# Four pre-normalised graph attention and gated graph layers over batch pairs

A Trainium2 kernel in Tile, and a series of changes to it. Each change is traced through the code, then its result is given.

Each pair of batch elements runs as a generator through four layers: eight-head masked attention, a single-head graph attention, `NL` gated GRU steps (the check's `ggw` has `NL` = 3) and a four-head graph attention. The loop at the end interleaves at most three pairs, and each `yield` hands the turn to the next pair. `const` holds the weights, `prep` holds set-up tiles and is closed before `work` and `small` open, `io` holds four `x` and four `adj` tiles, and `psum` has four two-bank tiles. TensorE multiplies and transposes into PSUM, VectorE and ScalarE evacuate, and GpSimd does SBUF-only arithmetic. Dependencies between tile accesses and the slots of each tag order the work.

## The inputs

The reference program's inputs, by name, type and shape:

~~~text
x: float32 [64, 256, 256]
adj: int32 [64, 256, 256]
L0_gnn_Wq: float32 [256, 256]
L0_gnn_Wk: float32 [256, 256]
L0_gnn_Wv: float32 [256, 256]
L0_gnn_Wo: float32 [256, 256]
L0_gnn_bo: float32 [256]
L1_gnn_W: float32 [256, 256]
L1_gnn_a: float32 [512, 1]
L2_gnn_weight: float32 [3, 256, 256]
L2_gnn_w_ih: float32 [768, 256]
L2_gnn_w_hh: float32 [768, 256]
L2_gnn_b_ih: float32 [768]
L2_gnn_b_hh: float32 [768]
L3_gnn_W: float32 [256, 256]
L3_gnn_b: float32 [256]
L3_gnn_a: float32 [4, 128]
~~~

## The kernel

This version passes the check below.

~~~python
import math
from contextlib import ExitStack
import concourse.bass as bass
import concourse.tile as tile
from concourse import mybir
from concourse.masks import make_identity
from concourse._compat import with_exitstack
FP = mybir.dt.float32
I32 = mybir.dt.int32
AF = mybir.ActivationFunctionType
ALU = mybir.AluOpType
AX = mybir.AxisListType
P = 128
EPS = 1e-5
BIG = 3.0e38
FILL0 = -1.0e9
FILL = -9.0e15
ALPHA = 0.2
@with_exitstack
def tile_adj_preln_d4(
    ctx: ExitStack,
    tc: tile.TileContext,
    x: bass.AP,
    adj: bass.AP,
    wq: bass.AP,
    wk: bass.AP,
    wv: bass.AP,
    wo: bass.AP,
    bo: bass.AP,
    w1: bass.AP,
    a1: bass.AP,
    ggw: bass.AP,
    w_ih: bass.AP,
    w_hh: bass.AP,
    b_ih: bass.AP,
    b_hh: bass.AP,
    w3: bass.AP,
    b3: bass.AP,
    a3: bass.AP,
    out: bass.AP,
):
    nc = tc.nc
    B, N, D = x.shape
    NL = ggw.shape[0]
    H0, H3 = 8, a3.shape[0]
    D0, C3 = D // H0, D // H3
    assert N == 2 * P and D == 2 * P and B % 2 == 0 and H0 == 8 and H3 == 4
    T = 4
    N2 = 2 * N
    SCALE = 1.0 / math.sqrt(D0)
    const = ctx.enter_context(tc.tile_pool(name="const", bufs=1))
    io = ctx.enter_context(tc.tile_pool(name="io", bufs=4))
    psum = ctx.enter_context(tc.tile_pool(name="psum", bufs=4, space=bass.MemoryType.PSUM))
    def bank2(name):
        return psum.tile([P, 2, 512], FP, tag="ps", name=name)
    def flat(ap):
        return ap.rearrange("p a b -> p (a b)")
    mm = nc.tensor.matmul
    def loads(p):
        xt = io.tile([P, T, D], FP, tag="x", name=f"x_{p}")
        at = io.tile([P, T, N], I32, tag="adj", name=f"adj_{p}")
        nc.sync.dma_start(xt, x[2 * p : 2 * p + 2].rearrange("g (c p) d -> p (g c) d", p=P))
        nc.sync.dma_start(at, adj[2 * p : 2 * p + 2].rearrange("g (c p) d -> p (g c) d", p=P))
        return xt, at
    loaded = {0: loads(0)}
    ident = const.tile([P, P], FP, name="ident")
    make_identity(nc, ident)
    mhalf = const.tile([P, T], FP, name="mhalf")
    nc.vector.memset(mhalf, -0.5)
    def load_w(name, w):
        t = const.tile([P, w.shape[0] // P, w.shape[1]], FP, name=name)
        nc.sync.dma_start(t, w.rearrange("(k p) o -> p k o", p=P))
        return t
    wq_sb = load_w("wq_sb", wq)
    wk_sb = load_w("wk_sb", wk)
    wv_sb = load_w("wv_sb", wv)
    wo_sb = load_w("wo_sb", wo)
    gg_sb = const.tile([P, NL, 2, D], FP, name="gg_sb")
    for l in range(NL):
        nc.sync.dma_start(gg_sb[:, l], ggw[l].rearrange("(k p) o -> p k o", p=P))
    def row_bcast(dst, vec):
        n = vec.shape[0]
        nc.sync.dma_start(
            dst, bass.AP(tensor=vec.tensor, offset=vec.offset, ap=[[0, P], [1, n]])
        )
    bo_bc = const.tile([P, D], FP, name="bo_bc")
    row_bcast(bo_bc, bo)
    w1a = const.tile([P, 2, D + 1], FP, name="w1a")
    nc.sync.dma_start(w1a[:, :, 0:D], w1.rearrange("(k p) o -> p k o", p=P))
    wa1_bc = const.tile([P, 2, P], FP, name="wa1_bc")
    w3a = const.tile([P, 2, D + H3], FP, name="w3a")
    wdst_bc = const.tile([P, 2, H3, P], FP, name="wdst_bc")
    b3a_bc = const.tile([P, D + H3], FP, name="b3a_bc")
    row_bcast(b3a_bc[:, 0:D], b3)
    wihT = const.tile([P, 2, 3 * D], FP, name="wihT")
    whhT = const.tile([P, 2, 3 * D], FP, name="whhT")
    brz = const.tile([P, 4], FP, name="brz")
    bih_sb = const.tile([P, 6], FP, name="bih_sb")
    bhh_sb = const.tile([P, 6], FP, name="bhh_sb")
    nc.sync.dma_start(bih_sb, b_ih.rearrange("(k p) -> p k", p=P))
    nc.sync.dma_start(bhh_sb, b_hh.rearrange("(k p) -> p k", p=P))
    with tc.tile_pool(name="prep", bufs=1) as prep:
        def transposed(dst, src, rows):
            n = rows // P
            for k in range(2):
                for o in range(0, n, 4):
                    m = min(4, n - o)
                    ps = bank2(f"tw_{k}_{o}")
                    for i in range(m):
                        nc.tensor.transpose(
                            ps[:, 0, i * P : (i + 1) * P],
                            src[:, o + i, k * P : (k + 1) * P],
                            ident,
                        )
                    nc.vector.tensor_copy(dst[:, k, o * P : (o + m) * P], ps[:, 0, 0 : m * P])
        for w, wT, nm in ((w_ih, wihT, "wih_sb"), (w_hh, whhT, "whh_sb")):
            t = prep.tile([P, 6, D], FP, tag="wg", bufs=2, name=nm)
            nc.sync.dma_start(t, w.rearrange("(k p) d -> p k d", p=P))
            transposed(wT, t, 3 * D)
        nc.vector.tensor_add(brz, bih_sb[:, 0:4], bhh_sb[:, 0:4])
        nc.vector.tensor_scalar_mul(brz, brz, 0.5)
        w1T = prep.tile([P, 2, D], FP, name="w1T")
        transposed(w1T, w1a, D)
        a1_sb = prep.tile([P, 2, 2], FP, name="a1_sb")
        nc.sync.dma_start(a1_sb.rearrange("p w k -> p (w k)"), a1.rearrange("(c p) e -> p (c e)", p=P))
        for f in range(2):
            ps = bank2(f"wa_{f}")
            for k in range(2):
                mm(ps[:, 0, 0:2], w1T[:, k, f * P : (f + 1) * P], a1_sb[:, :, k], start=k == 0, stop=k == 1)
            wa = prep.tile([P, 2], FP, tag="wa", bufs=2, name=f"wa_sb_{f}")
            nc.vector.tensor_copy(wa, ps[:, 0, 0:2])
            nc.vector.tensor_copy(wa1_bc[:, f, :], wa[:, 0:1].to_broadcast([P, P]))
            nc.vector.tensor_copy(w1a[:, f, D : D + 1], wa[:, 1:2])
        w3_sb = prep.tile([P, 2, D], FP, name="w3_sb")
        nc.sync.dma_start(w3_sb, w3.rearrange("(k p) o -> p k o", p=P))
        transposed(w3a, w3_sb, D)
        blk = prep.tile([P, 2, 2, H3], FP, name="blk")
        nc.vector.memset(blk, 0.0)
        for h in range(H3):
            r0 = (h * C3) % P
            for w in range(2):
                nc.sync.dma_start(
                    blk[r0 : r0 + C3, h * C3 // P, w, h : h + 1],
                    a3[h : h + 1, w * C3 : (w + 1) * C3].rearrange("o c -> c o"),
                )
        for f in range(2):
            ps = bank2(f"w3s_{f}")
            for k in range(2):
                mm(
                    ps[:, 0, 0 : 2 * H3],
                    w3_sb[:, k, f * P : (f + 1) * P],
                    blk[:, k].rearrange("p w h -> p (w h)"),
                    start=k == 0,
                    stop=k == 1,
                )
            nc.vector.tensor_copy(w3a[:, f, D : D + H3], ps[:, 0, 0:H3])
            ws = prep.tile([P, H3], FP, tag="ws", bufs=2, name=f"ws_{f}")
            nc.vector.tensor_copy(ws, ps[:, 0, H3 : 2 * H3])
            nc.vector.tensor_copy(wdst_bc[:, f], ws.unsqueeze(2).to_broadcast([P, H3, P]))
        b3_sb = prep.tile([P, 2], FP, name="b3_sb")
        nc.sync.dma_start(b3_sb, b3.rearrange("(k p) -> p k", p=P))
        b3_w = prep.tile([P, 2, P], FP, name="b3_w")
        nc.vector.tensor_copy(b3_w, b3_sb.unsqueeze(2).to_broadcast([P, 2, P]))
        blk_s = prep.tile([P, 2, H3], FP, name="blk_s")
        nc.vector.tensor_add(blk_s, blk[:, :, 0, :], blk[:, :, 1, :])
        ps = bank2("b3s")
        for k in range(2):
            mm(ps[:, 0, 0:H3], b3_w[:, k, :], blk_s[:, k, :], start=k == 0, stop=k == 1)
        nc.vector.tensor_copy(b3a_bc[:, D : D + H3], ps[:, 0, 0:H3])
    work = ctx.enter_context(tc.tile_pool(name="work", bufs=2))
    small = ctx.enter_context(tc.tile_pool(name="small", bufs=4))
    def w4(name):
        return work.tile([P, T, D], FP, tag="w4", bufs=17, name=name)
    def w4T(name):
        return w4(name).rearrange("p (a b) d -> p a (b d)", a=2)
    def w8(name):
        return work.tile([P, H0, N], FP, tag="w8", bufs=4, name=name)
    def mask(name):
        return work.tile([P, T, N], FP, tag="mask", bufs=2, name=name)
    def norm_relu_T(xt, nm):
        st = small.tile([P, T, 6], FP, tag="st", name=f"st_{nm}")
        mv = small.tile([P, T, 2], FP, tag="mv", name=f"mv_{nm}")
        for t in range(T):
            nc.vector.bn_stats(st[:, t, :], xt[:, t, :])
        for t in range(T):
            nc.vector.bn_aggr(mv[:, t, :], st[:, t, :])
        rs = small.tile([P, T], FP, tag="rs", name=f"rs_{nm}")
        nc.gpsimd.tensor_scalar_add(rs, mv[:, :, 1], EPS)
        nc.gpsimd.tensor_tensor(rs, rs, mhalf, ALU.pow)
        xn = w4(f"xn_{nm}")
        for t in range(T):
            nc.vector.tensor_scalar(
                xn[:, t, :], xt[:, t, :], mv[:, t, 0:1], rs[:, t : t + 1], ALU.subtract, ALU.mult
            )
        yield
        ps = bank2(f"psn_{nm}")
        for k in range(2):
            for t in range(T):
                nc.tensor.transpose(ps[:, k, t * P : (t + 1) * P], xn[:, t, k * P : (k + 1) * P], ident)
        hT = work.tile([P, 2, N2], FP, tag="hT", bufs=4, name=f"hT_{nm}")
        nc.scalar.activation(hT, ps, AF.Relu)
        return hT
    def token_mm(rhs, hT, ps4):
        for t in range(T):
            for k in range(2):
                mm(ps4[t], hT[:, k, t * P : (t + 1) * P], rhs[:, k, :], start=k == 0, stop=k == 1)
    def token_ps(name):
        ps = bank2(name)
        v = ps.rearrange("p a (b d) -> p (a b) d", d=D)
        return v, [v[:, t, :] for t in range(T)]
    def exp_rows(e, n, zs, nm):
        mx = small.tile([P, n], FP, tag=f"mx{n}", name=f"mx_{nm}")
        nc.vector.tensor_reduce(mx, e, AX.X, ALU.max, negate=True)
        for i in range(n):
            nc.scalar.activation(
                e[:, i, :], e[:, i, :], AF.Exp, bias=mx[:, i : i + 1], accum_out=zs[:, i : i + 1]
            )
    def layer0(xt, at, p):
        mb0 = mask(f"mb0_{p}")
        nc.vector.tensor_scalar(mb0, at, 0.0, BIG, ALU.is_gt, ALU.mult)
        nc.gpsimd.tensor_scalar_add(mb0, mb0, FILL0)
        hT = yield from norm_relu_T(xt, f"0_{p}")
        nc.gpsimd.tensor_add(xt, xt, bo_bc.unsqueeze(1).to_broadcast([P, T, D]))
        yield
        qk = []
        for w, nm in ((wq_sb, "q"), (wk_sb, "k")):
            ps = bank2(f"ps{nm}_{p}")
            for o in range(2):
                for k in range(2):
                    mm(ps[:, o, :], w[:, k, o * P : (o + 1) * P], hT[:, k, :], start=k == 0, stop=k == 1)
            t = w4T(f"{nm}T_{p}")
            nc.scalar.copy(t, ps)
            qk.append(t)
        qT, kT = qk
        psv, psv4 = token_ps(f"psv_{p}")
        token_mm(wv_sb, hT, psv4)
        v = w4(f"v_{p}")
        nc.vector.tensor_copy(v, psv)
        yield
        ctxs = w4(f"ctxs_{p}")
        def scores(t):
            g = t // 2
            s = w8(f"s_{p}_{t}")
            for half in range(2):
                ps = bank2(f"pss_{p}_{t}_{half}")
                for cc in range(2):
                    for j in range(2):
                        r = (2 * half + j) * D0
                        mm(
                            ps[:, j, cc * N : (cc + 1) * N],
                            qT[r : r + D0, cc, t * P : (t + 1) * P],
                            kT[r : r + D0, cc, g * N : (g + 1) * N],
                            start=True,
                            stop=True,
                        )
                nc.vector.scalar_tensor_tensor(
                    s[:, 4 * half : 4 * half + 4, :],
                    ps.rearrange("p a (b d) -> p (a b) d", d=N),
                    SCALE,
                    mb0[:, t : t + 1, :].to_broadcast([P, 4, N]),
                    ALU.mult,
                    ALU.min,
                )
            zs = small.tile([P, H0], FP, tag="zs8", name=f"zs0_{p}_{t}")
            exp_rows(s, H0, zs, f"0_{p}_{t}")
            return s, zs
        def attend(t, s, zs):
            g = t // 2
            pT = w8(f"pT_{p}_{t}").rearrange("p h (c d) -> p h c d", c=2)
            for half in range(2):
                ps = bank2(f"pst_{p}_{t}_{half}")
                psr = ps.rearrange("p a (b d) -> p (a b) d", d=P)
                for i in range(4):
                    for c in range(2):
                        nc.tensor.transpose(
                            psr[:, 2 * i + c, :], s[:, 4 * half + i, c * P : (c + 1) * P], ident
                        )
                dst = pT[:, 4 * half : 4 * half + 4].rearrange("p h c d -> p (h c d)")
                if half:
                    nc.scalar.copy(dst, flat(ps))
                else:
                    nc.vector.tensor_copy(dst, flat(ps))
            rz = small.tile([P, H0], FP, tag="rz8", name=f"rz0_{p}_{t}")
            nc.vector.reciprocal(rz, zs)
            ps = bank2(f"psc_{p}_{t}")
            for i in range(H0):
                h = 4 * (i % 2) + i // 2
                for c in range(2):
                    mm(
                        ps[:, 0, h * D0 : (h + 1) * D0],
                        pT[:, i, c, :],
                        v[:, 2 * g + c, h * D0 : (h + 1) * D0],
                        start=c == 0,
                        stop=c == 1,
                    )
            nc.vector.tensor_tensor(
                ctxs[:, t, :].rearrange("p (c h d) -> p c h d", c=2, d=D0),
                ps[:, 0, 0:D].rearrange("p (c h d) -> p c h d", c=2, d=D0),
                rz.rearrange("p (h c) -> p c h", c=2).unsqueeze(3).to_broadcast([P, 2, 4, D0]),
                ALU.mult,
            )
        before = None
        for t in range(T):
            now = (t, *scores(t))
            yield
            if before is not None:
                attend(*before)
                yield
            before = now
        attend(*before)
        yield
        ps = bank2(f"psct_{p}")
        for k in range(2):
            for t in range(T):
                nc.tensor.transpose(ps[:, k, t * P : (t + 1) * P], ctxs[:, t, k * P : (k + 1) * P], ident)
        cT = w4T(f"cT_{p}")
        nc.scalar.copy(cT, ps)
        yield
        pso, pso4 = token_ps(f"pso_{p}")
        token_mm(wo_sb, cT, pso4)
        nc.vector.tensor_add(xt, pso, xt)
        yield
    def layer1(xt, at, p):
        m1 = w4(f"m1_{p}")
        nc.vector.tensor_scalar(m1, at, 0.0, None, ALU.is_gt)
        yield
        ps, ps4 = token_ps(f"psm_{p}")
        for g in range(2):
            for cj in range(2):
                for ci in range(2):
                    nc.tensor.transpose(
                        ps4[2 * g + cj][:, ci * P : (ci + 1) * P],
                        m1[:, 2 * g + ci, cj * P : (cj + 1) * P],
                        ident,
                    )
        mb1 = mask(f"mb1_{p}")
        nc.vector.tensor_scalar(mb1, ps, BIG, FILL, ALU.mult, ALU.add)
        hT = yield from norm_relu_T(xt, f"1_{p}")
        yield
        psf = bank2(f"psf_{p}")
        for k in range(2):
            mm(psf[:, 0, :], wa1_bc[:, k, :], hT[:, k, :], start=k == 0, stop=k == 1)
        wh = w4(f"wh_{p}")
        f2 = small.tile([P, T], FP, tag="f2", name=f"f2_{p}")
        for g in range(2):
            ps = bank2(f"psw_{p}_{g}")
            for c in range(2):
                t = 2 * g + c
                for k in range(2):
                    mm(ps[:, c, 0 : D + 1], hT[:, k, t * P : (t + 1) * P], w1a[:, k, :], start=k == 0, stop=k == 1)
            nc.vector.tensor_copy(f2[:, 2 * g : 2 * g + 2].unsqueeze(2), ps[:, :, D : D + 1])
            nc.scalar.copy(wh[:, 2 * g : 2 * g + 2, :], ps[:, :, 0:D])
        e = w4(f"e1_{p}")
        for g in range(2):
            nc.vector.tensor_tensor(
                e[:, 2 * g : 2 * g + 2, :],
                psf[:, 0:1, g * N : (g + 1) * N].to_broadcast([P, 2, N]),
                f2[:, 2 * g : 2 * g + 2].unsqueeze(2).to_broadcast([P, 2, N]),
                ALU.add,
            )
        nc.vector.scalar_tensor_tensor(e, e, ALPHA, e, ALU.mult, ALU.max)
        nc.vector.tensor_tensor(e, e, mb1, ALU.min)
        zs = small.tile([P, T], FP, tag="zs4", name=f"zs1_{p}")
        exp_rows(e, T, zs, f"1_{p}")
        rz = small.tile([P, T], FP, tag="rz4", name=f"rz1_{p}")
        nc.vector.reciprocal(rz, zs)
        nc.vector.tensor_tensor(wh, wh, rz.unsqueeze(2).to_broadcast([P, T, D]), ALU.mult)
        yield
        ps, ps4 = token_ps(f"psh_{p}")
        for t in range(T):
            g, ci = divmod(t, 2)
            for cj in range(2):
                mm(
                    ps4[t],
                    e[:, 2 * g + cj, ci * P : (ci + 1) * P],
                    wh[:, 2 * g + cj, :],
                    start=cj == 0,
                    stop=cj == 1,
                )
        ex = w4(f"ex_{p}")
        nc.vector.tensor_scalar_min(ex, ps, 0.0)
        nc.scalar.activation(ex, ex, AF.Exp)
        nc.vector.scalar_tensor_tensor(ex, ex, -1.0, xt, ALU.add, ALU.add)
        nc.vector.scalar_tensor_tensor(xt, ps, 0.0, ex, ALU.max, ALU.add)
        yield
    def layer2(xt, at, p):
        am = mask(f"am_{p}")
        nc.vector.tensor_scalar(am, at, 0.0, None, ALU.not_equal)
        hT = yield from norm_relu_T(xt, f"2_{p}")
        yield
        for l in range(NL):
            nm = f"{p}_{l}"
            psm, psm4 = token_ps(f"psgm_{nm}")
            token_mm(gg_sb[:, l], hT, psm4)
            m = w4(f"m_{nm}")
            nc.scalar.copy(m, psm)
            yield
            psa = bank2(f"psa_{nm}")
            for o in range(2):
                for g in range(2):
                    for c in range(2):
                        mm(
                            psa[:, o, g * N : (g + 1) * N],
                            m[:, 2 * g + c, o * P : (o + 1) * P],
                            am[:, 2 * g + c, :],
                            start=c == 0,
                            stop=c == 1,
                        )
            aT = w4T(f"aT_{nm}")
            nc.scalar.copy(aT, psa)
            yield
            def gate(terms, o0, name):
                ps = bank2(f"{name}_{nm}")
                for o in range(2):
                    c0 = (o0 + o) * P
                    n = 0
                    for w, src in terms:
                        for k in range(2):
                            mm(
                                ps[:, o, :],
                                w[:, k, c0 : c0 + P],
                                src[:, k, :],
                                start=n == 0,
                                stop=n == 2 * len(terms) - 1,
                            )
                            n += 1
                return ps
            both = ((whhT, hT), (wihT, aT))
            def sigmoid(o0, name):
                ps = gate(both, o0, f"ps{name}")
                s = w4T(f"{name}_{nm}")
                for o in range(2):
                    nc.scalar.activation(
                        s[:, o, :], ps[:, o, :], AF.Tanh, bias=brz[:, o0 + o : o0 + o + 1], scale=0.5
                    )
                nc.vector.tensor_scalar(s, s, 0.5, 0.5, ALU.mult, ALU.add)
                return s
            r = sigmoid(0, "r")
            pshn = gate(((whhT, hT),), 4, "pshn")
            hn = w4T(f"hn_{nm}")
            for o in range(2):
                nc.vector.scalar_tensor_tensor(
                    hn[:, o, :], pshn[:, o, :], bhh_sb[:, 4 + o : 5 + o], r[:, o, :], ALU.add, ALU.mult
                )
            psin = gate(((wihT, aT),), 4, "psin")
            nc.vector.tensor_add(hn, psin, hn)
            for o in range(2):
                nc.scalar.activation(hn[:, o, :], hn[:, o, :], AF.Tanh, bias=bih_sb[:, 4 + o : 5 + o])
            yield
            z = sigmoid(2, "z")
            hnew = work.tile([P, 2, N2], FP, tag="hT", bufs=4, name=f"hg_{nm}")
            nc.gpsimd.tensor_sub(hnew, hT, hn)
            nc.vector.tensor_mul(hnew, hnew, z)
            nc.vector.tensor_add(hnew, hnew, hn)
            hT = hnew
            yield
        ps, ps4 = token_ps(f"psx_{p}")
        for t in range(T):
            for k in range(2):
                nc.tensor.transpose(ps4[t][:, k * P : (k + 1) * P], hT[:, k, t * P : (t + 1) * P], ident)
        nc.vector.tensor_add(xt, ps, xt)
        yield
    def layer3(xt, at, p):
        mb3 = mask(f"mb3_{p}")
        nc.vector.tensor_scalar(mb3, at, 1.0, BIG, ALU.is_equal, ALU.mult)
        nc.gpsimd.tensor_scalar_add(mb3, mb3, FILL)
        hT = yield from norm_relu_T(xt, f"3_{p}")
        yield
        f = work.tile([P, T, D + H3], FP, tag="f3", bufs=1, name=f"f3_{p}")
        for g in range(2):
            ps = bank2(f"psf3_{p}_{g}")
            for c in range(2):
                t = 2 * g + c
                for k in range(2):
                    mm(ps[:, c, 0 : D + H3], hT[:, k, t * P : (t + 1) * P], w3a[:, k, :], start=k == 0, stop=k == 1)
            nc.vector.tensor_tensor(
                f[:, 2 * g : 2 * g + 2, :],
                ps[:, :, 0 : D + H3],
                b3a_bc.unsqueeze(1).to_broadcast([P, 2, D + H3]),
                ALU.add,
            )
        sd = w8(f"sd_{p}").rearrange("p (h g) d -> p h (g d)", h=H3)
        for half in range(2):
            ps = bank2(f"pssd_{p}_{half}")
            for j in range(2):
                for k in range(2):
                    mm(ps[:, j, :], wdst_bc[:, k, 2 * half + j, :], hT[:, k, :], start=k == 0, stop=k == 1)
            nc.scalar.copy(sd[:, 2 * half : 2 * half + 2, :], ps)
        yield
        def scores(t):
            g = t // 2
            e = w4(f"e3_{p}_{t}")
            nc.vector.tensor_tensor(
                e,
                sd[:, :, g * N : (g + 1) * N],
                f[:, t, D : D + H3].unsqueeze(2).to_broadcast([P, H3, N]),
                ALU.add,
            )
            nc.vector.scalar_tensor_tensor(e, e, ALPHA, e, ALU.mult, ALU.max)
            nc.vector.tensor_tensor(e, e, mb3[:, t : t + 1, :].to_broadcast([P, H3, N]), ALU.min)
            zs = small.tile([P, H3], FP, tag="zs4", name=f"zs3_{p}_{t}")
            exp_rows(e, H3, zs, f"3_{p}_{t}")
            return e, zs
        def attend(t, e, zs):
            g = t // 2
            ps = bank2(f"pst3_{p}_{t}")
            psr = ps.rearrange("p a (b d) -> p (a b) d", d=P)
            for h in range(H3):
                for c in range(2):
                    nc.tensor.transpose(psr[:, 2 * h + c, :], e[:, h, c * P : (c + 1) * P], ident)
            eT = w4(f"eT_{p}_{t}").rearrange("p h (c d) -> p (h c) d", c=2)
            nc.scalar.copy(eT, psr)
            rz = small.tile([P, H3], FP, tag="rz4", name=f"rz3_{p}_{t}")
            nc.vector.reciprocal(rz, zs)
            pso = bank2(f"pso3_{p}_{t}")
            for h in range(H3):
                for c in range(2):
                    mm(
                        pso[:, 0, h * C3 : (h + 1) * C3],
                        eT[:, 2 * h + c, :],
                        f[:, 2 * g + c, h * C3 : (h + 1) * C3],
                        start=c == 0,
                        stop=c == 1,
                    )
            o = small.tile([P, D], FP, tag="o3", bufs=2, name=f"o3_{p}_{t}")
            nc.vector.tensor_tensor(
                o.rearrange("p (h d) -> p h d", d=C3),
                pso[:, 0, 0:D].rearrange("p (h d) -> p h d", d=C3),
                rz.unsqueeze(2).to_broadcast([P, H3, C3]),
                ALU.mult,
            )
            nc.gpsimd.tensor_add(xt[:, t, :], o, xt[:, t, :])
        before = None
        for t in range(T):
            now = (t, *scores(t))
            yield
            if before is not None:
                attend(*before)
                yield
            before = now
        attend(*before)
        nc.sync.dma_start(out[2 * p : 2 * p + 2].rearrange("g (c p) d -> p (g c) d", p=P), xt)
        yield
    def pair(p):
        xt, at = loaded.pop(p)
        if p + 1 < B // 2:
            loaded[p + 1] = loads(p + 1)
        for layer in (layer0, layer1, layer2, layer3):
            yield from layer(xt, at, p)
    LEAD, UNDER_WAY = 7, 3
    active, p = [], 0
    while active or p < B // 2:
        if p < B // 2 and (not active or (len(active) < UNDER_WAY and active[-1][1] >= LEAD)):
            active.append([pair(p), 0])
            p += 1
        for item in list(active):
            try:
                next(item[0])
                item[1] += 1
            except StopIteration:
                active.remove(item)
_INS = [
    "x", "adj", "L0_gnn_Wq", "L0_gnn_Wk", "L0_gnn_Wv", "L0_gnn_Wo", "L0_gnn_bo", "L1_gnn_W", "L1_gnn_a",
    "L2_gnn_weight", "L2_gnn_w_ih", "L2_gnn_w_hh", "L2_gnn_b_ih", "L2_gnn_b_hh",
    "L3_gnn_W", "L3_gnn_b", "L3_gnn_a",
]
def kernel(**inputs):
    import numpy as _np
    import concourse.bacc as _bacc
    import concourse.tile as _tile
    from concourse import mybir as _mybir
    from concourse.bass_utils import run_bass_kernel_spmd as _run
    nc = _bacc.Bacc("TRN2", target_bir_lowering=False, num_devices=1)
    arrays, args = {}, []
    for name in _INS:
        a = _np.ascontiguousarray(inputs[name])
        arrays[f"in_{name}_dram"] = a
        args.append(
            nc.dram_tensor(f"in_{name}_dram", a.shape, _mybir.dt.from_np(a.dtype), kind="ExternalInput").ap()
        )
    shape = arrays["in_x_dram"].shape
    args.append(nc.dram_tensor("out_0_dram", shape, FP, kind="ExternalOutput").ap())
    with _tile.TileContext(nc) as tc:
        tile_adj_preln_d4(tc, *args)
    r = _run(nc, [arrays], core_ids=[0])
    return r.results[0]["out_0_dram"]
~~~

## The check

Each version is built for the chip and then run in the instruction-level simulator with its race detector on. The run must end, and the outputs must be finite and agree with the reference within bounds. A version can fail by a data race (a PSUM bank conflict among them), a semaphore race, a deadlock, NaN or inf, wrong values, a read of memory that it has not written, or a refusal by the build. The simulator fills memory that was never written with NaN and refuses most reads of bytes that still belong to an earlier tile. Tile gives a tile its slot at its first write; tiles of one tag take their slots in the order in which the code first writes them, while other ready work may be reordered; a deadlock over slots is found when the kernel is built.

## Change 1, to the kernel above

~~~diff
--- before.py
+++ after.py
@@ -92,7 +92,7 @@
     wdst_bc = const.tile([P, 2, H3, P], FP, name="wdst_bc")
     b3a_bc = const.tile([P, D + H3], FP, name="b3a_bc")
     row_bcast(b3a_bc[:, 0:D], b3)
-    wihT = const.tile([P, 2, 3 * D], FP, name="wihT")
+    giT = const.tile([P, NL, 2, 3 * D], FP, name="giT")
     whhT = const.tile([P, 2, 3 * D], FP, name="whhT")
     brz = const.tile([P, 4], FP, name="brz")
     bih_sb = const.tile([P, 6], FP, name="bih_sb")
@@ -113,10 +113,30 @@
                             ident,
                         )
                     nc.vector.tensor_copy(dst[:, k, o * P : (o + m) * P], ps[:, 0, 0 : m * P])
+        gg_sb = prep.tile([P, NL, 2, D], FP, name="gg_sb")
+        for l in range(NL):
+            nc.sync.dma_start(gg_sb[:, l], ggw[l].rearrange("(k p) o -> p k o", p=P))
+        wihT = prep.tile([P, 2, 3 * D], FP, name="wihT")
         for w, wT, nm in ((w_ih, wihT, "wih_sb"), (w_hh, whhT, "whh_sb")):
             t = prep.tile([P, 6, D], FP, tag="wg", bufs=2, name=nm)
             nc.sync.dma_start(t, w.rearrange("(k p) d -> p k d", p=P))
             transposed(wT, t, 3 * D)
+        HALF = 3 * D // 2
+        for l in range(NL):
+            ggT = prep.tile([P, 2, D], FP, tag="ggT", bufs=2, name=f"ggT_{l}")
+            transposed(ggT, gg_sb[:, l], D)
+            for f in range(2):
+                ps = bank2(f"gi_{l}_{f}")
+                for half in range(2):
+                    for k in range(2):
+                        mm(
+                            ps[:, half, 0:HALF],
+                            ggT[:, k, f * P : (f + 1) * P],
+                            wihT[:, k, half * HALF : (half + 1) * HALF],
+                            start=k == 0,
+                            stop=k == 1,
+                        )
+                nc.scalar.copy(giT[:, l, f, :].rearrange("p (h e) -> p h e", h=2), ps[:, :, 0:HALF])
         nc.vector.tensor_add(brz, bih_sb[:, 0:4], bhh_sb[:, 0:4])
         nc.vector.tensor_scalar_mul(brz, brz, 0.5)
         w1T = prep.tile([P, 2, D], FP, name="w1T")
@@ -170,14 +190,22 @@
     work = ctx.enter_context(tc.tile_pool(name="work", bufs=2))
     small = ctx.enter_context(tc.tile_pool(name="small", bufs=4))
     def w4(name):
-        return work.tile([P, T, D], FP, tag="w4", bufs=17, name=name)
+        return work.tile([P, T, D], FP, tag="w4", bufs=16, name=name)
     def w4T(name):
         return w4(name).rearrange("p (a b) d -> p a (b d)", a=2)
     def w8(name):
         return work.tile([P, H0, N], FP, tag="w8", bufs=4, name=name)
     def mask(name):
-        return work.tile([P, T, N], FP, tag="mask", bufs=2, name=name)
-    def norm_relu_T(xt, nm):
+        return work.tile([P, T, N], FP, tag="mask", bufs=3, name=name)
+    def to_T(src, ps):
+        for k in range(2):
+            for t in range(T):
+                nc.tensor.transpose(ps[:, k, t * P : (t + 1) * P], src[:, t, k * P : (k + 1) * P], ident)
+    def to_tokens(src, ps4):
+        for t in range(T):
+            for k in range(2):
+                nc.tensor.transpose(ps4[t][:, k * P : (k + 1) * P], src[:, k, t * P : (t + 1) * P], ident)
+    def norm_relu_T(xt, nm, both=False):
         st = small.tile([P, T, 6], FP, tag="st", name=f"st_{nm}")
         mv = small.tile([P, T, 2], FP, tag="mv", name=f"mv_{nm}")
         for t in range(T):
@@ -192,14 +220,14 @@
             nc.vector.tensor_scalar(
                 xn[:, t, :], xt[:, t, :], mv[:, t, 0:1], rs[:, t : t + 1], ALU.subtract, ALU.mult
             )
+        if both:
+            nc.vector.tensor_scalar_max(xn, xn, 0.0)
         yield
         ps = bank2(f"psn_{nm}")
-        for k in range(2):
-            for t in range(T):
-                nc.tensor.transpose(ps[:, k, t * P : (t + 1) * P], xn[:, t, k * P : (k + 1) * P], ident)
+        to_T(xn, ps)
         hT = work.tile([P, 2, N2], FP, tag="hT", bufs=4, name=f"hT_{nm}")
         nc.scalar.activation(hT, ps, AF.Relu)
-        return hT
+        return (hT, xn) if both else hT
     def token_mm(rhs, hT, ps4):
         for t in range(T):
             for k in range(2):
@@ -386,22 +414,17 @@
     def layer2(xt, at, p):
         am = mask(f"am_{p}")
         nc.vector.tensor_scalar(am, at, 0.0, None, ALU.not_equal)
-        hT = yield from norm_relu_T(xt, f"2_{p}")
+        hT, h = yield from norm_relu_T(xt, f"2_{p}", both=True)
         yield
         for l in range(NL):
             nm = f"{p}_{l}"
-            psm, psm4 = token_ps(f"psgm_{nm}")
-            token_mm(gg_sb[:, l], hT, psm4)
-            m = w4(f"m_{nm}")
-            nc.scalar.copy(m, psm)
-            yield
             psa = bank2(f"psa_{nm}")
             for o in range(2):
                 for g in range(2):
                     for c in range(2):
                         mm(
                             psa[:, o, g * N : (g + 1) * N],
-                            m[:, 2 * g + c, o * P : (o + 1) * P],
+                            h[:, 2 * g + c, o * P : (o + 1) * P],
                             am[:, 2 * g + c, :],
                             start=c == 0,
                             stop=c == 1,
@@ -425,7 +448,7 @@
                             )
                             n += 1
                 return ps
-            both = ((whhT, hT), (wihT, aT))
+            both = ((whhT, hT), (giT[:, l], aT))
             def sigmoid(o0, name):
                 ps = gate(both, o0, f"ps{name}")
                 s = w4T(f"{name}_{nm}")
@@ -442,7 +465,7 @@
                 nc.vector.scalar_tensor_tensor(
                     hn[:, o, :], pshn[:, o, :], bhh_sb[:, 4 + o : 5 + o], r[:, o, :], ALU.add, ALU.mult
                 )
-            psin = gate(((wihT, aT),), 4, "psin")
+            psin = gate(((giT[:, l], aT),), 4, "psin")
             nc.vector.tensor_add(hn, psin, hn)
             for o in range(2):
                 nc.scalar.activation(hn[:, o, :], hn[:, o, :], AF.Tanh, bias=bih_sb[:, 4 + o : 5 + o])
@@ -454,10 +477,14 @@
             nc.vector.tensor_add(hnew, hnew, hn)
             hT = hnew
             yield
+            if l < NL - 1:
+                ps, ps4 = token_ps(f"psh2_{nm}")
+                to_tokens(hT, ps4)
+                h = w4(f"h_{nm}")
+                nc.scalar.copy(h, ps)
+                yield
         ps, ps4 = token_ps(f"psx_{p}")
-        for t in range(T):
-            for k in range(2):
-                nc.tensor.transpose(ps4[t][:, k * P : (k + 1) * P], hT[:, k, t * P : (t + 1) * P], ident)
+        to_tokens(hT, ps4)
         nc.vector.tensor_add(xt, ps, xt)
         yield
     def layer3(xt, at, p):
~~~

The GRU input weights are folded with `ggw` into a new `giT`, layer 2 aggregates `h` directly, `w4` drops to 16 slots, `mask` rises to 3, and a second `gg_sb` is placed in `prep`. Two things are to be checked: whether `giT`, both `gg_sb` tiles and the other pools fit together in an SBUF partition, and whether 16 `w4` slots cover the tiles alive at once, `h` included.

`ggw` has `NL` = 3 layers. `gg_sb = const.tile([P, NL, 2, D], FP, name="gg_sb")` still takes 6 KiB per partition of `const`, although the later `gg_sb = prep.tile(...)` rebinds the name. `giT` of `[P, NL, 2, 3 * D]` takes 18 KiB where `wihT` took 6. The other `const` tiles sum to about 25.7 KiB, so `const` reaches 49.7 KiB. The four `x` and four `adj` slots of `io` add 32 KiB, and `prep` is closed.

The Trainium skill's page "SBUF — State Buffer" leaves about 208 KiB usable, so about 126.3 KiB remain. `work` asks for 16 · 4 (`w4`) + 4 · 8 (`w8`) + 3 · 4 (`mask`) + 4 · 4 (`hT`) + 4.06 (`f3`) = 128.06 KiB. That is more than remains, even before `small` is counted.

In the slots there is no fault: layer 0 keeps at most `qT`, `kT`, `v` and `ctxs` alive, layer 2 at most three tiles with `h` counted, and three pairs need 12 of 16. The pool `work` cannot be placed, so the build stops there.

Verdict: the build refuses it.

Result: the version was refused by the build.

~~~text
ValueError: Not enough space for pool "work" with 128.0625 kb per partition, max_allocated=0 in MemoryType.SB. There was 126.125 kb per partition left
  Pool allocated at kernel.py:190
  line 611, in kernel: tile_adj_preln_d4(tc, *args)
~~~

## Change 2, to the kernel above

~~~diff
--- before.py
+++ after.py
@@ -174,7 +174,7 @@
     def w4T(name):
         return w4(name).rearrange("p (a b) d -> p a (b d)", a=2)
     def w8(name):
-        return work.tile([P, H0, N], FP, tag="w8", bufs=4, name=name)
+        return work.tile([P, H0, N], FP, tag="w8", bufs=5, name=name)
     def mask(name):
         return work.tile([P, T, N], FP, tag="mask", bufs=2, name=name)
     def norm_relu_T(xt, nm):
~~~

The `w8` tag, which holds the `s`, `pT` and `sd` tiles, gets five slots in place of four. Two things are to be checked: whether the `work` pool with the fifth `w8` slot fits in an SBUF partition beside `const`, `io` and `small`, and whether each write into a reused `w8` slot follows the last read of the tile that held it before.

A `w8` tile of `[P, H0, N]` floats takes 8 KiB per partition, so five slots take 40 KiB. `work` becomes 17 · 4 (`w4`) + 40 + 2 · 4 (`mask`) + 4 · 4 (`hT`) + 4.06 (`f3`) = 136.06 KiB. `io` takes 32 KiB. `const` takes 8 KiB for the four projections, 6 for `gg_sb` with `NL` = 3, 12 for `wihT` and `whhT`, 4 for `wdst_bc` and about 7.7 for the rest, which is 37.7 KiB.

The three sum to about 205.8 KiB. The Trainium skill's page "SBUF — State Buffer" gives about 208 KiB usable, so about 2.2 KiB are left for `small`. `small` needs 2 KiB for two `o3` slots, 0.375 for four `st` slots and 1.125 for nine tags of four 32-byte slots: 3.5 KiB. It does not fit.

The reuse order of `w8` is sound in itself, since a slot passes on only after every accessor of its old tile. It does not decide the result, because the build refuses the pool `small`.

Verdict: the build refuses it.

Result: the version was refused by the build.

~~~text
ValueError: Not enough space for pool "small" with 3.5 kb per partition, max_allocated=0 in MemoryType.SB. There was 2.0625 kb per partition left
  Pool allocated at kernel.py:171
  line 584, in kernel: tile_adj_preln_d4(tc, *args)
~~~

## Change 3, to the kernel above

~~~diff
--- before.py
+++ after.py
@@ -75,9 +75,6 @@
     wk_sb = load_w("wk_sb", wk)
     wv_sb = load_w("wv_sb", wv)
     wo_sb = load_w("wo_sb", wo)
-    gg_sb = const.tile([P, NL, 2, D], FP, name="gg_sb")
-    for l in range(NL):
-        nc.sync.dma_start(gg_sb[:, l], ggw[l].rearrange("(k p) o -> p k o", p=P))
     def row_bcast(dst, vec):
         n = vec.shape[0]
         nc.sync.dma_start(
@@ -92,7 +89,7 @@
     wdst_bc = const.tile([P, 2, H3, P], FP, name="wdst_bc")
     b3a_bc = const.tile([P, D + H3], FP, name="b3a_bc")
     row_bcast(b3a_bc[:, 0:D], b3)
-    wihT = const.tile([P, 2, 3 * D], FP, name="wihT")
+    giT = const.tile([P, NL, 2, 3 * D], FP, name="giT")
     whhT = const.tile([P, 2, 3 * D], FP, name="whhT")
     brz = const.tile([P, 4], FP, name="brz")
     bih_sb = const.tile([P, 6], FP, name="bih_sb")
@@ -113,10 +110,30 @@
                             ident,
                         )
                     nc.vector.tensor_copy(dst[:, k, o * P : (o + m) * P], ps[:, 0, 0 : m * P])
+        gg_sb = prep.tile([P, NL, 2, D], FP, name="gg_sb")
+        for l in range(NL):
+            nc.sync.dma_start(gg_sb[:, l], ggw[l].rearrange("(k p) o -> p k o", p=P))
+        wihT = prep.tile([P, 2, 3 * D], FP, name="wihT")
         for w, wT, nm in ((w_ih, wihT, "wih_sb"), (w_hh, whhT, "whh_sb")):
             t = prep.tile([P, 6, D], FP, tag="wg", bufs=2, name=nm)
             nc.sync.dma_start(t, w.rearrange("(k p) d -> p k d", p=P))
             transposed(wT, t, 3 * D)
+        HALF = 3 * D // 2
+        for l in range(NL):
+            ggT = prep.tile([P, 2, D], FP, tag="ggT", bufs=2, name=f"ggT_{l}")
+            transposed(ggT, gg_sb[:, l], D)
+            for f in range(2):
+                ps = bank2(f"gi_{l}_{f}")
+                for half in range(2):
+                    for k in range(2):
+                        mm(
+                            ps[:, half, 0:HALF],
+                            ggT[:, k, f * P : (f + 1) * P],
+                            wihT[:, k, half * HALF : (half + 1) * HALF],
+                            start=k == 0,
+                            stop=k == 1,
+                        )
+                nc.scalar.copy(giT[:, l, f, :].rearrange("p (h e) -> p h e", h=2), ps[:, :, 0:HALF])
         nc.vector.tensor_add(brz, bih_sb[:, 0:4], bhh_sb[:, 0:4])
         nc.vector.tensor_scalar_mul(brz, brz, 0.5)
         w1T = prep.tile([P, 2, D], FP, name="w1T")
@@ -170,14 +187,22 @@
     work = ctx.enter_context(tc.tile_pool(name="work", bufs=2))
     small = ctx.enter_context(tc.tile_pool(name="small", bufs=4))
     def w4(name):
-        return work.tile([P, T, D], FP, tag="w4", bufs=17, name=name)
+        return work.tile([P, T, D], FP, tag="w4", bufs=16, name=name)
     def w4T(name):
         return w4(name).rearrange("p (a b) d -> p a (b d)", a=2)
     def w8(name):
         return work.tile([P, H0, N], FP, tag="w8", bufs=4, name=name)
     def mask(name):
-        return work.tile([P, T, N], FP, tag="mask", bufs=2, name=name)
-    def norm_relu_T(xt, nm):
+        return work.tile([P, T, N], FP, tag="mask", bufs=3, name=name)
+    def to_T(src, ps):
+        for k in range(2):
+            for t in range(T):
+                nc.tensor.transpose(ps[:, k, t * P : (t + 1) * P], src[:, t, k * P : (k + 1) * P], ident)
+    def to_tokens(src, ps4):
+        for t in range(T):
+            for k in range(2):
+                nc.tensor.transpose(ps4[t][:, k * P : (k + 1) * P], src[:, k, t * P : (t + 1) * P], ident)
+    def norm_relu_T(xt, nm, both=False):
         st = small.tile([P, T, 6], FP, tag="st", name=f"st_{nm}")
         mv = small.tile([P, T, 2], FP, tag="mv", name=f"mv_{nm}")
         for t in range(T):
@@ -192,14 +217,14 @@
             nc.vector.tensor_scalar(
                 xn[:, t, :], xt[:, t, :], mv[:, t, 0:1], rs[:, t : t + 1], ALU.subtract, ALU.mult
             )
+        if both:
+            nc.vector.tensor_scalar_max(xn, xn, 0.0)
         yield
         ps = bank2(f"psn_{nm}")
-        for k in range(2):
-            for t in range(T):
-                nc.tensor.transpose(ps[:, k, t * P : (t + 1) * P], xn[:, t, k * P : (k + 1) * P], ident)
+        to_T(xn, ps)
         hT = work.tile([P, 2, N2], FP, tag="hT", bufs=4, name=f"hT_{nm}")
         nc.scalar.activation(hT, ps, AF.Relu)
-        return hT
+        return (hT, xn) if both else hT
     def token_mm(rhs, hT, ps4):
         for t in range(T):
             for k in range(2):
@@ -386,22 +411,17 @@
     def layer2(xt, at, p):
         am = mask(f"am_{p}")
         nc.vector.tensor_scalar(am, at, 0.0, None, ALU.not_equal)
-        hT = yield from norm_relu_T(xt, f"2_{p}")
+        hT, h = yield from norm_relu_T(xt, f"2_{p}", both=True)
         yield
         for l in range(NL):
             nm = f"{p}_{l}"
-            psm, psm4 = token_ps(f"psgm_{nm}")
-            token_mm(gg_sb[:, l], hT, psm4)
-            m = w4(f"m_{nm}")
-            nc.scalar.copy(m, psm)
-            yield
             psa = bank2(f"psa_{nm}")
             for o in range(2):
                 for g in range(2):
                     for c in range(2):
                         mm(
                             psa[:, o, g * N : (g + 1) * N],
-                            m[:, 2 * g + c, o * P : (o + 1) * P],
+                            h[:, 2 * g + c, o * P : (o + 1) * P],
                             am[:, 2 * g + c, :],
                             start=c == 0,
                             stop=c == 1,
@@ -425,7 +445,7 @@
                             )
                             n += 1
                 return ps
-            both = ((whhT, hT), (wihT, aT))
+            both = ((whhT, hT), (giT[:, l], aT))
             def sigmoid(o0, name):
                 ps = gate(both, o0, f"ps{name}")
                 s = w4T(f"{name}_{nm}")
@@ -442,7 +462,7 @@
                 nc.vector.scalar_tensor_tensor(
                     hn[:, o, :], pshn[:, o, :], bhh_sb[:, 4 + o : 5 + o], r[:, o, :], ALU.add, ALU.mult
                 )
-            psin = gate(((wihT, aT),), 4, "psin")
+            psin = gate(((giT[:, l], aT),), 4, "psin")
             nc.vector.tensor_add(hn, psin, hn)
             for o in range(2):
                 nc.scalar.activation(hn[:, o, :], hn[:, o, :], AF.Tanh, bias=bih_sb[:, 4 + o : 5 + o])
@@ -454,10 +474,14 @@
             nc.vector.tensor_add(hnew, hnew, hn)
             hT = hnew
             yield
+            if l < NL - 1:
+                ps, ps4 = token_ps(f"psh2_{nm}")
+                to_tokens(hT, ps4)
+                h = w4(f"h_{nm}")
+                nc.scalar.copy(h, ps)
+                yield
         ps, ps4 = token_ps(f"psx_{p}")
-        for t in range(T):
-            for k in range(2):
-                nc.tensor.transpose(ps4[t][:, k * P : (k + 1) * P], hT[:, k, t * P : (t + 1) * P], ident)
+        to_tokens(hT, ps4)
         nc.vector.tensor_add(xt, ps, xt)
         yield
     def layer3(xt, at, p):
~~~

The product of `ggw` and `w_ih` is computed once into `giT`, `gg_sb` and `wihT` move into `prep`, layer 2 aggregates `h` directly, `w4` gets 16 slots and `mask` 3. Two things are to be checked: whether 16 `w4` slots let every first write proceed with `h` alive across yields, and whether `giT` applied to the aggregated `h` equals the former `wihT` path in every layer `l`.

`UNDER_WAY = 3` bounds the active pairs. Per pair, `w4` is fullest in layer 0 with `qT`, `kT`, `v` and `ctxs`, four tiles. In layer 2 `h` lives across two yields at `l` = 0 and one later; its last reads, the `psa` products, stand before the first write of `aT`. Then `aT`, `r` and `hn` make three, and the next `h` is written after `hn` and `z` were last read. Three pairs need at most 12 of 16 slots, and one live mask each fills 3. In bytes, `const` 43.7, `io` 32, `work` 128.06 and `small` 3.5 sum to 207.3 KiB of about 208. No line after `prep` closes reads `gg_sb` or `wihT`.

`ggT` puts the output index of `ggw` on partitions, so `giT[d, e]` is the sum over `o` of `ggw[l][d, o] * w_ih[e, o]`, 384 columns per bank. The former path summed `h`, `am`, `ggw` and `wihT` over the same indices, and only the grouping differs. `h` is `xn` after `tensor_scalar_max`, the token layout of `hT`, and `to_tokens(hT, ps4)` renews it while `l < NL - 1`.

Verdict: it passes the check.

Result: the version passed the check.

## Change 4, on top of change 3

~~~diff
--- before.py
+++ after.py
@@ -415,13 +415,18 @@
         yield
         for l in range(NL):
             nm = f"{p}_{l}"
+            psm, psm4 = token_ps(f"psgm_{nm}")
+            token_mm(gg_sb[:, l], hT, psm4)
+            m = w4(f"m_{nm}")
+            nc.scalar.copy(m, psm)
+            yield
             psa = bank2(f"psa_{nm}")
             for o in range(2):
                 for g in range(2):
                     for c in range(2):
                         mm(
                             psa[:, o, g * N : (g + 1) * N],
-                            h[:, 2 * g + c, o * P : (o + 1) * P],
+                            m[:, 2 * g + c, o * P : (o + 1) * P],
                             am[:, 2 * g + c, :],
                             start=c == 0,
                             stop=c == 1,
~~~

Layer 2 again multiplies `hT` by `gg_sb[:, l]` into a tile `m` and aggregates `m` instead of `h`, while the gates keep `giT`. Two things are to be checked: whether `gg_sb`, a tile of the `prep` pool, still owns its bytes when `layer2` reads it, and whether the `ggw` factor enters the product of `giT[:, l]` and `aT` exactly once.

`gg_sb` is a 6 KiB tile of `prep`, whose `with` block ends before `work` and `small` open. With `const` at 43.7 KiB and `io` at 32, about 132.3 of 208 KiB remain, and the two pools take 131.56. `work` therefore lies over at least part of `gg_sb`, and writes there need `gg_sb` released, which needs every accessor done.

`token_mm(gg_sb[:, l], hT, psm4)` is such an accessor in every pair. Pair 0 builds its masks, `hT` and `w4` tiles in `work`, so its way to the store into `out` stands behind that release. Pair 0's own read needs an `hT` tile of `work`, and with more than four pairs the release also needs the read in pair 4, which needs its `x` tile. Tag `x` has `bufs=4`, and pairs 0 to 3 hold all four; the slot of pair 0 returns only after its store. The `adj` slot of pair 0 returns only after `mb3`, a tile of `work`, is written. Store, slot, load, read and release form a circle.

There is a second fault: `ggw` enters twice, once through `m` and once through `giT[:, l]`. Those wrong values would need a run, while the circle is met during the build.

Verdict: it deadlocks.

Result: the version deadlocked.

~~~text
DeadlockException: Deadlock detected!
Tile x_4_2696 (needed by I-2698, InstDMACopy from kernel.py::62) is waiting for a slot of tag 'x' of pool 'io' (bufs=4); all of that tag's slots are held by x_0_64, x_1_292, x_2_509, x_3_884.
Tile adj_4_2697 (needed by I-2699, InstDMACopy from kernel.py::63) is waiting for a slot of tag 'adj' of pool 'io' (bufs=4); all of that tag's slots are held by adj_0_65, adj_1_293, adj_2_510, adj_3_885.
If the tiles on a line above must be live at the same time, raise bufs= for their tag or give some of them another tag.
  line 612, in kernel: with _tile.TileContext(nc) as tc:
~~~

## Change 5, to the kernel above

~~~diff
--- before.py
+++ after.py
@@ -170,7 +170,7 @@
     work = ctx.enter_context(tc.tile_pool(name="work", bufs=2))
     small = ctx.enter_context(tc.tile_pool(name="small", bufs=4))
     def w4(name):
-        return work.tile([P, T, D], FP, tag="w4", bufs=17, name=name)
+        return work.tile([P, T, D], FP, tag="w4", bufs=16, name=name)
     def w4T(name):
         return w4(name).rearrange("p (a b) d -> p a (b d)", a=2)
     def w8(name):
~~~

The `w4` tag gets 16 slots in place of 17, with nothing else altered. Two things are to be checked: whether 16 slots hold all `w4` tiles that the interleaved pairs keep alive at any first write, and whether every tile whose slot is awaited can be released without an instruction that itself depends on the waiting tile.

`UNDER_WAY = 3` limits `active` to three pairs. In layer 0 a pair holds `qT`, `kT` and `v`, and `attend(0)` first writes `ctxs`, which makes four; `cT` is written after the transposes have read `ctxs` for the last time. Layer 1 holds `wh` and `e1`, two. Layer 2 peaks at `aT`, `r` and `hn`, three. Layer 3 holds two score tiles, or one beside `eT`, two. Three pairs thus reach at most 3 · 4 = 12 live tiles at any first write in code order, and 16 slots cover that.

First writes of the tag follow code order, so the holders of `w4` slots are earlier tiles. `xn` is released by its transposes, `qT` and `kT` by `scores(3)`, `v` by `attend(3)`, and the `e3` tiles by the transposes ahead of `eT`. Each of these readers belongs to the same pair as its tile and stands ahead of the first writes counted after it, so none depends on the waiting tile. `work` only shrinks, by 4 KiB.

Verdict: it passes the check.

Result: the version passed the check.

## Change 6, on top of change 3

~~~diff
--- before.py
+++ after.py
@@ -445,7 +445,7 @@
                             )
                             n += 1
                 return ps
-            both = ((whhT, hT), (giT[:, l], aT))
+            both = ((whhT, hT), (wihT, aT))
             def sigmoid(o0, name):
                 ps = gate(both, o0, f"ps{name}")
                 s = w4T(f"{name}_{nm}")
~~~

The pair `both`, from which `sigmoid` builds the `r` and `z` gates, takes `wihT` in place of `giT[:, l]`, while `psin` keeps `giT[:, l]`. Two things are to be checked: whether `wihT`, a tile of the `prep` pool, still owns its bytes when `gate` reads it, and whether the `r` and `z` gates receive the `ggw` factor that `aT` needs.

`wihT` is a 6 KiB tile of `prep`, and that pool is closed before `work` and `small` open. `const` at 43.7 KiB and `io` at 32 leave about 132.3 of 208 KiB, of which `work` and `small` take 131.56. `work` thus covers at least part of `wihT`, and a write there must wait until `wihT` is released, after all its accessors.

With `both = ((whhT, hT), (wihT, aT))`, `sigmoid(0, "r")` and `sigmoid(2, "z")` read `wihT` in every pair. Pair 0 keeps its masks, `hT` and `w4` tiles in `work`, so its store stands behind the release. Pair 0's own gates need `hT` and `aT` tiles of `work`, and with more than four pairs the release also needs the gates of pair 4, and these need that pair's `x` and `adj`. Both tags have `bufs=4`, pairs 0 to 3 hold the slots, and pair 0 gives its `x` back only once its store is done and its `adj` only once `mb3` is written. The circle is closed and no load of pair 4 can start.

A second fault lies in the values: `aT` aggregates plain `h`, so `r` and `z` lose the `ggw` factor. That would show only in a run, after the build.

Verdict: it deadlocks.

Result: the version deadlocked.

~~~text
DeadlockException: Deadlock detected!
Tile x_4_2597 (needed by I-2599, InstDMACopy from kernel.py::62) is waiting for a slot of tag 'x' of pool 'io' (bufs=4); all of that tag's slots are held by x_0_64, x_1_292, x_2_509, x_3_884.
Tile adj_4_2598 (needed by I-2600, InstDMACopy from kernel.py::63) is waiting for a slot of tag 'adj' of pool 'io' (bufs=4); all of that tag's slots are held by adj_0_65, adj_1_293, adj_2_510, adj_3_885.
If the tiles on a line above must be live at the same time, raise bufs= for their tag or give some of them another tag.
  line 607, in kernel: with _tile.TileContext(nc) as tc:
~~~

## Change 7, to the kernel above

~~~diff
--- before.py
+++ after.py
@@ -176,8 +176,16 @@
     def w8(name):
         return work.tile([P, H0, N], FP, tag="w8", bufs=4, name=name)
     def mask(name):
-        return work.tile([P, T, N], FP, tag="mask", bufs=2, name=name)
-    def norm_relu_T(xt, nm):
+        return work.tile([P, T, N], FP, tag="mask", bufs=3, name=name)
+    def to_T(src, ps):
+        for k in range(2):
+            for t in range(T):
+                nc.tensor.transpose(ps[:, k, t * P : (t + 1) * P], src[:, t, k * P : (k + 1) * P], ident)
+    def to_tokens(src, ps4):
+        for t in range(T):
+            for k in range(2):
+                nc.tensor.transpose(ps4[t][:, k * P : (k + 1) * P], src[:, k, t * P : (t + 1) * P], ident)
+    def norm_relu_T(xt, nm, both=False):
         st = small.tile([P, T, 6], FP, tag="st", name=f"st_{nm}")
         mv = small.tile([P, T, 2], FP, tag="mv", name=f"mv_{nm}")
         for t in range(T):
@@ -192,14 +200,14 @@
             nc.vector.tensor_scalar(
                 xn[:, t, :], xt[:, t, :], mv[:, t, 0:1], rs[:, t : t + 1], ALU.subtract, ALU.mult
             )
+        if both:
+            nc.vector.tensor_scalar_max(xn, xn, 0.0)
         yield
         ps = bank2(f"psn_{nm}")
-        for k in range(2):
-            for t in range(T):
-                nc.tensor.transpose(ps[:, k, t * P : (t + 1) * P], xn[:, t, k * P : (k + 1) * P], ident)
+        to_T(xn, ps)
         hT = work.tile([P, 2, N2], FP, tag="hT", bufs=4, name=f"hT_{nm}")
         nc.scalar.activation(hT, ps, AF.Relu)
-        return hT
+        return (hT, xn) if both else hT
     def token_mm(rhs, hT, ps4):
         for t in range(T):
             for k in range(2):
~~~

The `mask` tag gets three slots in place of two, helpers `to_T` and `to_tokens` are added, and `norm_relu_T` takes an optional `both` flag. Two things are to be checked: whether the `work` pool with a third `mask` slot and 17 `w4` slots fits in an SBUF partition, and whether `norm_relu_T` called without `both` issues the same transposes and returns `hT` alone.

`work` holds 17 · 4 KiB for `w4`, 4 · 8 for `w8`, 3 · 4 for `mask`, 4 · 4 for `hT` and 4.06 for `f3`, which is 132.06 KiB per partition. `const` with `NL` = 3 takes about 37.7 KiB, `io` 32 and `small` 3.5, and `prep` is closed before `work` opens. The sum is about 205.3 KiB. The Trainium skill's page "SBUF — State Buffer" gives about 208 KiB usable, so all pools fit. A pair keeps one mask alive at a time, and three slots serve three pairs.

The four layers call `norm_relu_T(xt, ...)` with two arguments, so `both` is `False` and the line `nc.vector.tensor_scalar_max(xn, xn, 0.0)` is passed over. `to_T(xn, ps)` runs `k` over 2 and `t` over `T` in the same nesting, from `src[:, t, k * P : (k + 1) * P]` into `ps[:, k, t * P : (t + 1) * P]`: the same eight transposes in the same order. `return (hT, xn) if both else hT` yields the single tile `hT` that each `yield from` binds, so the arithmetic and its dependencies are unchanged.

Verdict: it passes the check.

Result: the version passed the check.
